# A change to a kernel

A Trainium2 kernel in Tile. Each change is traced through the code before it is run; then its result is given, and at the end why.

## The inputs

From the reference program:

~~~python
kernel_name = 'mk_perceiver_d2_seqx_r4_6a7776'
~~~

The reference program's inputs, by name, type and shape:

~~~text
x: float32 [16, 64, 256]
ctx_1024: float32 [16, 1024, 256]
L0_xattn_Wq: float32 [256, 16, 64]
L0_xattn_bq: float32 [16, 64]
L0_xattn_Wk: float32 [256, 16, 64]
L0_xattn_bk: float32 [16, 64]
L0_xattn_Wv: float32 [256, 16, 64]
L0_xattn_bv: float32 [16, 64]
L0_xattn_Wo: float32 [16, 64, 256]
L0_xattn_bo: float32 [256]
L0_attn_wq: float32 [256, 64]
L0_attn_bq: float32 [64]
L0_attn_wqc: float32 [64, 128]
L0_attn_bqc: float32 [128]
L0_attn_wqr: float32 [256, 128]
L0_attn_bqr: float32 [128]
L0_attn_wkv: float32 [256, 64]
L0_attn_bkv: float32 [64]
L0_attn_wkr: float32 [256, 128]
L0_attn_bkr: float32 [128]
L0_attn_wkc: float32 [64, 128]
L0_attn_bkc: float32 [128]
L0_attn_wv: float32 [64, 256]
L0_attn_bv: float32 [256]
L0_attn_wo: float32 [256, 256]
L0_attn_bo: float32 [256]
L0_ffn_theta: float32 [256, 256]
L0_ffn_phi: float32 [256, 256]
L0_ffn_theta_noise: float32 [256, 256]
L0_ffn_phi_noise: float32 [256, 256]
L1_xattn_gamma_x: float32 [256]
L1_xattn_beta_x: float32 [256]
L1_xattn_gamma_l: float32 [256]
L1_xattn_beta_l: float32 [256]
L1_xattn_Wq: float32 [256, 512]
L1_xattn_Wkv: float32 [256, 1024]
L1_xattn_Wo: float32 [512, 256]
L1_attn_Wq: float32 [256, 1024]
L1_attn_Wk: float32 [256, 1024]
L1_attn_Wv: float32 [256, 1024]
L1_attn_Wpost: float32 [1024, 256]
L1_ffn_Wr: float32 [256, 8]
L1_ffn_W1: float32 [8, 256, 1024]
L1_ffn_W2: float32 [8, 1024, 256]
~~~

## The kernel

This version passes the check below. Parts that the changes do not touch are left out, as marked.

~~~python
from contextlib import ExitStack
import concourse.bass as bass
import concourse.tile as tile
from concourse import mybir
from concourse.masks import make_identity
from concourse._compat import with_exitstack
F32 = mybir.dt.float32
AF = mybir.ActivationFunctionType
ALU = mybir.AluOpType
AX = mybir.AxisListType
P = 128
B, M, D = 16, 64, 256
NTOK = B * M
NT = NTOK // P
NC = D // P
N = 1024
NKT = N // P
EPS = 1e-5
MASKED = -3.0e38
TWO_PI = 6.283185307179586
ROUND = 12582912.0
# ... lines 22 to 28 stand in the diff
NROWB = 2048
A_WQ, A_WKV, A_WQR, A_WQRS, A_WKR, A_WKRS = 0, 64, 128, 256, 384, 512
K2_COS, K2_SIN, K2_CAUSAL, K2_HEAD, K2_HALF = 0, 64, 128, 192, 200
NK2 = 456
K6_TRI, K6_IOTA, K6_COL, K6_DESC, K6_SEL = 0, 128, 256, 257, 265
NK6 = 1289
@with_exitstack
def kernel_body(
    ctx: ExitStack,
# ... lines 38 to 65 left out
):
    nc = tc.nc
    glob = ctx.enter_context(tc.tile_pool(name="glob", bufs=1))
    small = ctx.enter_context(tc.tile_pool(name="small", bufs=4))
    ps = ctx.enter_context(tc.tile_pool(name="ps", bufs=3, space=bass.MemoryType.PSUM))
    xs = glob.tile([P, NT, D], F32, tag="xs", name="xs")
    ident = glob.tile([P, P], F32, tag="ident", name="ident")
    cols = glob.tile([P, NCOL], F32, tag="cols", name="cols")
    eps = glob.tile([P, 1], F32, tag="eps", name="eps")
    cstat = glob.tile([P, B * NKT, 2], F32, tag="cstat", name="cstat")
    cshift, crstd = cstat[:, :, 0], cstat[:, :, 1]
    def bank(shape, name):
        return ps.tile(shape, F32, tag="p", name=name)
    def copy(n, dst, src):
        if n % 2:
            nc.scalar.copy(dst, src)
        else:
            nc.vector.tensor_copy(dst, src)
    def load_weight(pool, w, name):
        t = pool.tile([P, w.shape[0] // P, w.shape[1]], F32, tag="w", name=name)
        nc.gpsimd.dma_start(out=t, in_=w.rearrange("(c p) n -> p c n", p=P))
        return t
# ... lines 88 to 99 stand in the diff
            nc.vector.tensor_scalar(
                dst[:, t, :], src[:, t, :], mv[:, t, 0:1], rstd[:, t : t + 1],
                ALU.subtract, ALU.mult,
            )
    def turn_tile(pool, xn, key, gain=None, shift=None):
        hT = pool.tile([P, NC, P], F32, tag="hT", name=f"hT_{key}")
        pt = bank([P, NC, P], f"lnT_{key}")
        for c in range(NC):
            nc.tensor.transpose(pt[:, c, :], xn[:, 0, c * P : (c + 1) * P], ident)
        if gain is None:
            nc.vector.tensor_copy(hT, pt)
        else:
            for c in range(NC):
                nc.scalar.activation(
                    hT[:, c, :], pt[:, c, :], AF.Identity,
                    bias=cols[:, shift + c : shift + c + 1],
                    scale=cols[:, gain + c : gain + c + 1],
                )
        return hT
    def project_tile(dst, w, w0, m, hT):
        for c in range(NC):
            nc.tensor.matmul(
                dst, lhsT=w[:, c, w0 : w0 + m], rhs=hT[:, c, :],
                start=(c == 0), stop=(c == NC - 1),
            )
    def soft_exp(pool, s, n, key):
        nmax = small.tile([P, 1], F32, tag="nmax", name=f"nmax_{key}")
        nc.vector.tensor_reduce(nmax, s, AX.X, ALU.max, negate=True)
        pr = pool.tile([P, n], F32, tag="pr", name=f"pr_{key}")
        total = small.tile([P, 1], F32, tag="total", name=f"total_{key}")
        nc.scalar.activation(pr, s, AF.Exp, bias=nmax, scale=1.0, accum_out=total)
        return pr, total
    def soft_norm(pr, total, key):
        inv = small.tile([P, 1], F32, tag="inv", name=f"inv_{key}")
        nc.vector.reciprocal(inv, total)
        nc.vector.tensor_scalar(pr, pr, inv, None, ALU.mult)
    wpool = ctx.enter_context(tc.tile_pool(name="wbig", bufs=4))
    stc = ExitStack()
    cpool = stc.enter_context(tc.tile_pool(name="ctx", bufs=6))
    stx = ExitStack()
# ... lines 140 to 147 stand in the diff
        nc.sync.dma_start(
            out=t,
            in_=context[b, h * 512 : (h + 1) * 512, :].rearrange("(t p) d -> p t d", p=P),
        )
# ... lines 152 to 157 stand in the diff
    make_identity(nc, ident)
# ... lines 159 to 166 stand in the diff
    aw2 = side.tile([64, 512], F32, tag="aw2", name="aw2")
    awo = side.tile([P, NC, D], F32, tag="awo", name="awo")
    wcs = side.tile([P, NC, 2, D], F32, tag="wcs", name="f_wcs")
    wqb = side.tile([P, NC, 16], F32, tag="wqb", name="x_wqb")
    bqk = side.tile([P, 16], F32, tag="bqk", name="x_bqk")
# ... lines 172 to 224 stand in the diff
    head = k2[:, K2_HEAD : K2_HEAD + 8].unsqueeze(2).broadcast_to([P, 8, 64])
    def small_stages(t):
        v = {}
        def norm(key):
            v["xn"] = a_one.tile([P, 1, D], F32, tag="xn", name=f"xn_{key}_{t}")
            layer_norm(a_one, xs[:, t : t + 1, :], v["xn"], f"{key}_{t}", 1)
        def turn(key):
            v["hT"] = turn_tile(a_one, v["xn"], f"{key}_{t}")
        def project():
            hT = v["hT"]
# ... lines 235 to 248 left out
            qT = a_one.tile([P, 2, P], F32, tag="qT", name=f"a_qT_{t}")
            kT = a_one.tile([P, 2, P], F32, tag="kT", name=f"a_kT_{t}")
# ... lines 251 to 287 left out
            v["oT"] = a_one.tile([P, 2, P], F32, tag="oT", name=f"a_oT_{t}")
# ... lines 289 to 300 left out
            pr = a_two.tile([P, 8, 64], F32, tag="pr", name=f"a_pr_{t}_{g}")
            nc.vector.scalar_tensor_tensor(pr, sc, 0.25, causal, ALU.mult, ALU.add)
            mx = small.tile([P, 8], F32, tag="mx", name=f"a_mx_{t}_{g}")
# ... lines 304 to 308 left out
            sm = small.tile([P, 8], F32, tag="sm", name=f"a_sm_{t}_{g}")
# ... lines 310 to 313 left out
        def self_turn(g):
            pr = v.pop(("pr", g))
            pt = bank([P, 4, P], f"a_pt_{t}_{g}")
            for j in range(4):
                nc.tensor.transpose(
                    pt[:, j, :], pr[:, 2 * j : 2 * j + 2, :].rearrange("p h k -> p (h k)"), ident
                )
            v["pT", g] = a_one.tile([P, 4, P], F32, tag="pT", name=f"a_pT_{t}_{g}")
            nc.scalar.copy(v["pT", g], pt)
        def self_attend(g):
            pT = v.pop(("pT", g))
            po = bank([P, P], f"a_po_{t}_{g}")
            for u in range(2):
                for j in range(4):
                    f0 = g * P + 32 * j
                    nc.tensor.matmul(
                        po[32 * j : 32 * j + 32, 64 * u : 64 * u + 64],
                        lhsT=v["vm"][:, u, f0 : f0 + 32], rhs=pT[:, j, 64 * u : 64 * u + 64],
                        start=True, stop=True,
                    )
            nc.scalar.copy(v["oT"][:, g, :], po)
# ... lines 335 to 370 left out
    st = ExitStack()
    two = st.enter_context(tc.tile_pool(name="x_two", bufs=2))
    one = st.enter_context(tc.tile_pool(name="x_one", bufs=1))
    ps_s = st.enter_context(tc.tile_pool(name="x_ps_s", bufs=2, space=bass.MemoryType.PSUM))
    ps_o = st.enter_context(tc.tile_pool(name="x_ps_o", bufs=1, space=bass.MemoryType.PSUM))
    NPAIR = 8
    NSTEP = B * NPAIR
    PER_TILE = 2 * NPAIR
    ctxT, qT, qk, kb, pT, acc, pct, oT, probs = {}, {}, {}, {}, {}, {}, {}, {}, {}
    def queries(t, g):
        if g == 0:
            qT[t] = one.tile([P, NPAIR, P], F32, tag="qT", name=f"x_qT_{t}")
        pq = bank([P, 4, P], f"x_pq_{t}_{g}")
        for j in range(4):
            i = 4 * g + j
            for c in range(NC):
                nc.tensor.matmul(
                    pq[:, j, :], lhsT=wq1[:, c, i * P : (i + 1) * P],
                    rhs=hT_x[t][:, c, :],
                    start=(c == 0), stop=(c == NC - 1),
                )
        for j in range(4):
            i = 4 * g + j
            nc.vector.tensor_scalar(
                qT[t][:, i, :], pq[:, j, :], cols[:, C_XBQ + i : C_XBQ + i + 1], 0.125,
                ALU.add, ALU.mult,
            )
    def key_bias(t):
        kb[t] = two.tile([P, 2, NPAIR], F32, tag="kb", name=f"x_kb_{t}")
        pb = bank([P, NPAIR, 2], f"x_pb_{t}")
        for c in range(NC):
            nc.tensor.matmul(
                pb, lhsT=hT_x[t][:, c, :], rhs=wqb[:, c, :],
                start=(c == 0), stop=(c == NC - 1),
            )
        b3 = bqk.rearrange("p (i h) -> p i h", h=2)
        for u in range(2):
            for h in range(2):
                at = slice(64 * u, 64 * u + 64)
                nc.vector.tensor_tensor(
                    kb[t][64 * h : 64 * h + 64, u, :], pb[at, :, h], b3[at, :, h], ALU.add
                )
    def absorb(t, g):
        if g == 0:
            qk[t] = two.tile([P, NC, 2, 16, M], F32, tag="qk", name=f"x_qk_{t}")
        pa = [bank([P, 2, NC, P], f"x_pa_{t}_{g}_{h}") for h in range(2)]
        for j in range(2):
            i = 2 * g + j
            for c in range(NC):
                for h in range(2):
                    r = slice(64 * h, 64 * h + 64)
                    nc.tensor.matmul(
                        pa[h][:, j, c, :], lhsT=wkT1[r, i, c * P : (c + 1) * P],
                        rhs=qT[t][r, i, :], start=True, stop=True,
                    )
        for h in range(2):
            for j in range(2):
                i = 2 * g + j
                copy(
                    h, qk[t][:, :, :, 2 * i + h, :],
                    pa[h][:, j].rearrange("p c (u q) -> p c u q", q=M),
                )
    def turn_context(b, g):
        if g == 0:
            ctxT[b] = two.tile([P, NC, N], F32, tag="ctxT", name=f"ctxT_{b}")
        h, c = g // 2, g % 2
        src = ctx_tiles[b][h]
        pt = bank([P, 4, P], f"ctxT_{b}_{g}")
# ... lines 439 to 448 stand in the diff
        sc = ps_s.tile([P, N], F32, tag="s", name=f"x_s_{s}")
        for n in range(2):
            for c in range(NC):
                nc.tensor.matmul(
                    sc[:, n * 512 : (n + 1) * 512],
# ... lines 454 to 457 left out
        nmax = small.tile([P, 1], F32, tag="nmax", name=f"nmax_x_{s}")
        nc.vector.tensor_reduce(nmax, sc, AX.X, ALU.max, negate=True)
        add = kb[t][:, u, i : i + 1]
        shift = small.tile([P, 1], F32, tag="shift", name=f"shift_x_{s}")
        nc.vector.scalar_tensor_tensor(shift, nmax, add, add, ALU.subtract, ALU.add)
        pr = two.tile([P, N], F32, tag="pr", name=f"pr_x_{s}")
        total = small.tile([P, 1], F32, tag="total", name=f"total_x_{s}")
        nc.scalar.activation(pr, sc, AF.Exp, bias=shift, scale=1.0, accum_out=total)
        probs[s] = pr, total
    def turn_probs(s):
        pr, total = probs.pop(s)
# ... lines 469 to 471 left out
            pT[w] = two.tile([P, NKT, 2, P], F32, tag="pT", name=f"x_pT_{w}")
# ... lines 473 to 482 left out
            pct[t] = one.tile([P, NC, 16, P], F32, tag="pct", name=f"x_pct_{t}")
# ... lines 484 to 495 left out
    def values(t, g):
        if g == 0:
            oT[t] = one.tile([P, NPAIR, P], F32, tag="oT", name=f"x_oT_{t}")
        pv = bank([P, 4, P], f"x_pv_{t}_{g}")
# ... lines 500 to 510 left out
        nc.vector.tensor_tensor(
            oT[t][:, 4 * g : 4 * g + 4, :], pv, bv.unsqueeze(2).broadcast_to([P, 4, P]), ALU.add
        )
    def output(t):
        po = bank([P, D], f"x_out_{t}")
        for i in range(NPAIR):
            nc.tensor.matmul(
                po, lhsT=oT[t][:, i, :], rhs=wo1[:, i, :],
                start=(i == 0), stop=(i == NPAIR - 1),
            )
        nc.vector.tensor_tensor(xs[:, t, :], po, xs[:, t, :], ALU.add)
# ... lines 522 to 536 stand in the diff
        if i == 2 and b + 2 < B:
            ctx_tiles[b + 2] = load_ctx(b + 2)
        if s == NSTEP - PER_TILE + 2:
            wkv4 = load_weight(wpool, l_wkv, "wkv4")
            wqo4 = wpool.tile([P, NC, 1024], F32, tag="w", name="wqo4")
# ... lines 542 to 549 left out
            raw = {hh: load_half(cpool, hh // 2, hh % 2, "l_ctx") for hh in range(2)}
        if s == NSTEP - 6:
            raw[2] = load_half(cpool, 1, 0, "l_ctx")
            inverse_std(crstd, crstd)
            nc.vector.scalar_tensor_tensor(
                cshift, cshift, -1.0, crstd, ALU.mult, ALU.mult
            )
        if s + 1 < NSTEP:
            scores(s + 1)
        turn_probs(s)
        if s >= 2:
# ... lines 561 to 572 stand in the diff
                norm_x(t + 1)
                hT_x[t + 1] = turn_tile(x_h, xn_x.pop(t + 1), f"x_{t + 1}")
            elif at in (7, 8):
                queries(t + 1, at - 7)
            elif at == 9:
                key_bias(t + 1)
            elif 10 <= at < 14:
                absorb(t + 1, at - 10)
    assert not pieces
# ... lines 582 to 586 left out
    pieces = small_stages(NT - 1)
    st.close()
    stx.close()
    with ExitStack() as st:
        one = st.enter_context(tc.tile_pool(name="l_one", bufs=1))
        two = st.enter_context(tc.tile_pool(name="l_two", bufs=2))
        prp = st.enter_context(tc.tile_pool(name="l_pr", bufs=3))
        kp = st.enter_context(tc.tile_pool(name="l_k", bufs=10))
        ps_s = st.enter_context(tc.tile_pool(name="l_ps_s", bufs=2, space=bass.MemoryType.PSUM))
        ps_o = st.enter_context(tc.tile_pool(name="l_ps_o", bufs=1, space=bass.MemoryType.PSUM))
        NPAIR = 4
        NSTEP = B * NPAIR
        NHALF = 2 * B
        PER_TILE = 2 * NPAIR
        k4 = wpool.tile([P, 2, N], F32, tag="w", name="k4")
        nc.sync.dma_start(out=k4, in_=k4_in.rearrange("p (u n) -> p u n", u=2))
        spare = wpool.tile([P, 2, 4, D], F32, tag="w", name="l_ctx_spare")
        wq4 = wqo4[:, 0, :].rearrange("p (c n) -> p c n", c=NC)
        wo4 = wqo4[:, 1, :].rearrange("p (c n) -> p c n", n=D)
        eps2 = one.tile([P, 1], F32, tag="eps2", name="l_eps2")
        nc.gpsimd.memset(eps2, EPS * EPS)
        blx = one.tile([P, NC], F32, tag="blx", name="l_blx")
# ... lines 609 to 615 stand in the diff
                b, h = divmod(hh, 2)
                raw[hh] = load_half(cpool, b, h, "l_ctx", spare[:, hh // 4 % 2] if hh % 4 == 3 else None)
        def normalise(qq):
# ... lines 619 to 621 left out
            for k in (2 * g, 2 * g + 1):
                at = 4 * hh + k
# ... lines 624 to 632 left out
                cnT[hh] = two.tile([P, NC, 512], F32, tag="cnT", name=f"l_cnT_{hh}")
# ... lines 634 to 663 left out
                kr2 = kT[b, i, n] = kp.tile([P, 512], F32, tag="kT", name=f"l_kT_{b}_{i}_{n}")
# ... lines 665 to 692 left out
            xn[t] = two.tile([P, D], F32, tag="xn", name=f"l_xn_{t}")
# ... lines 694 to 700 left out
            hT[t] = one.tile([P, 2, NC, P], F32, tag="hT", name=f"hT_l_{t}")
# ... lines 702 to 710 left out
        def queries(t):
            qT[t] = two.tile([P, NPAIR, P], F32, tag="qT", name=f"l_qT_{t}")
            for w, key in ((wq4, "pq"), (wkv4, "pkl")):
                pq = bank([P, NPAIR, P], f"l_{key}_{t}")
                for i in range(NPAIR):
                    for c in range(NC):
                        nc.tensor.matmul(
                            pq[:, i, :], lhsT=w[:, c, i * P : (i + 1) * P], rhs=hT[t][:, 0, c, :],
                            start=(c == 0), stop=(c == NC - 1),
                        )
                if key == "pq":
                    nc.scalar.mul(qT[t], pq, 0.125)
                else:
                    for h in range(2):
                        r = slice(64 * h, 64 * h + 64)
                        copy(h, klat[r, :, h, :], pq[r])
        def latent_values(t):
            vlat[t] = two.tile([P, 512], F32, tag="vlat", name=f"l_vlat_{t}")
            pv = bank([P, 512], f"l_pvl_{t}")
            for c in range(NC):
                nc.tensor.matmul(
                    pv, lhsT=hT[t][:, 1, c, :], rhs=wkv4[:, c, 512:1024],
# ... lines 733 to 735 left out
        plat = [
            one.tile([P, 2 * NPAIR, P], F32, tag=f"plat{k}", name=f"l_plat_{k}") for k in range(2)
# ... lines 738 to 740 left out
        def scores(w):
            b, g = divmod(w, 2)
            t, u = divmod(b, 2)
            at = slice(u * M, (u + 1) * M)
# ... lines 745 to 763 stand in the diff
            total = small.tile([P, 2], F32, tag="total2", name=f"total_l_{w}")
            totall = small.tile([P, 2], F32, tag="totall", name=f"totall_l_{w}")
            prl = two.tile([P, 2, M], F32, tag="prl", name=f"prl_l_{w}")
            pr = []
            for h in range(2):
                one_h = slice(h, h + 1)
                nc.vector.tensor_reduce(nmax[:, one_h], sc[h], AX.X, ALU.max, negate=True)
                nc.vector.tensor_tensor(nmax[:, one_h], nmax[:, one_h], nmaxl[:, one_h], ALU.min)
                pr.append(prp.tile([P, N], F32, tag="pr", name=f"pr_l_{w}_{h}"))
# ... lines 773 to 780 left out
        def turn_probs(s):
# ... lines 782 to 788 left out
                pT[w] = two.tile([P, NKT, 2, P], F32, tag="pT", name=f"l_pT_{w}")
# ... lines 790 to 796 left out
            if h == 1:
# ... lines 798 to 800 left out
                pt = bank([P, 2, M], f"l_ptl_{w}")
                nc.tensor.transpose(
                    pt.rearrange("p j q -> p (j q)"), prl.rearrange("p h k -> p (h k)"), ident
                )
                for e in range(2):
                    copy(
                        e,
                        plat[t % 2][64 * u : 64 * u + 64, :, u * M : (u + 1) * M].rearrange(
                            "p (i h) q -> p i h q", h=2
                        )[:, 2 * g : 2 * g + 2, e, :],
# ... lines 811 to 835 stand in the diff
            for i in range(NPAIR):
                for c in range(NC + 1):
                    for h in range(2):
                        e0 = i * P + 64 * h
                        slot = 4 * (i // 2) + 2 * h + i % 2
                        nc.tensor.matmul(
                            pv[64 * h : 64 * h + 64, i, :],
                            lhsT=wkv4[:, c, 512 + e0 : 576 + e0] if c < NC
                            else vlat[t][:, e0 : e0 + 64],
# ... lines 845 to 883 left out
        for s in range(NSTEP):
# ... lines 885 to 900 left out
            if t + 1 < NT:
# ... lines 902 to 907 left out
                elif at == 5:
                    queries(t + 1)
                elif at == 6:
                    latent_values(t + 1)
        assert not pieces
        for c in range(NC):
            gather(NSTEP // 2 - 1, c)
        values(NT - 1)
        output(NT - 1)
# ... lines 917 to 1071 stand in the diff
        hot = one.tile([P, NT, NE], F32, tag="hot", name="m_hot")
        nc.vector.tensor_reduce(red, pl, AX.X, ALU.max)
        nc.vector.tensor_tensor(prob, pl, each(red), ALU.subtract)
        nc.scalar.activation(prob, prob, AF.Exp)
        nc.vector.tensor_reduce(red, prob, AX.X, ALU.add)
        nc.vector.reciprocal(red, red)
        nc.vector.tensor_tensor(prob, prob, each(red), ALU.mult)
        nc.vector.tensor_reduce(top, prob, AX.X, ALU.max)
# ... lines 1080 to 1085 left out
        pr = bank([P, NT, NE], "m_rank")
        nc.tensor.matmul(pr, lhsT=k6[:, K6_TRI : K6_TRI + P], rhs=flat, start=True, stop=True)
        pn = bank([P, NT, NE], "m_count")
        nc.tensor.matmul(pn, lhsT=ones, rhs=flat, start=True, stop=True)
        before = one.tile([P, NT, NE], F32, tag="before", name="m_before")
# ... lines 1091 to 1167 left out
def _constants(np):
# ... lines 1169 to 1176 left out
    k2 = np.zeros((P, NK2), f)
# ... lines 1178 to 1186 left out
    k6 = np.zeros((P, NK6), f)
# ... lines 1188 to 1191 left out
    for e in range(8):
        k6[e, K6_SEL + e * P : K6_SEL + (e + 1) * P] = 1.0
    return k2, np.ascontiguousarray(k4), k6
def _layout(np, a):
    def columns(v, n):
        v = np.reshape(v, (-1,))
        return v.reshape(n, -1).T
    def tall(v):
        c = np.zeros((P, 1), np.float32)
        c[: v.size, 0] = v
# ... lines 1202 to 1207 stand in the diff
            columns(a["L0_xattn_bv"], 8),
            tall(a["L0_attn_bq"]),
            tall(a["L0_attn_bkv"]),
# ... lines 1211 to 1214 left out
            tall(a["L0_attn_bkr"]),
            tall(swapped(a["L0_attn_bkr"])),
            columns(a["L1_xattn_gamma_l"], 2),
# ... lines 1218 to 1223 stand in the diff
    rows = np.concatenate(
        [
            a["L0_xattn_bo"],
# ... lines 1227 to 1230 left out
    rowsb = np.concatenate(
        [np.reshape(a["L0_xattn_bk"], (-1,)), np.reshape(a["L0_xattn_bq"], (-1,))]
    )[None, :]
    k2, k4, k6 = _constants(np)
# ... lines 1235 to 1300 left out
~~~

## The check

Each version is built for the chip and then run in the instruction-level simulator with its race detector on. The run must end, and the outputs must be finite and agree with the reference within bounds. A version can fail by a data race, a semaphore race, a deadlock, NaN or inf, wrong values, a read of memory that it has not written, or a refusal by the build. The simulator fills memory that was never written with NaN and refuses most reads of bytes that still belong to an earlier tile. Tile gives a tile its slot at its first write; tiles of one tag take their slots in the order in which the code first writes them, while other ready work may be reordered; a deadlock over slots is found when the kernel is built.

## Change 1, to the kernel above

~~~diff
--- before.py
+++ after.py
@@ -22,7 +22,8 @@
 C_XBQ, C_XBV = 0, 8
 C_BQ, C_BKV, C_BQC, C_BKC, C_BQR, C_BQRS, C_BKR, C_BKRS = range(16, 24)
 C_GL, C_BL, C_GX, C_BX = 24, 26, 28, 30
-NCOL = 32
+C_XBK = 32
+NCOL = 48
 R_XBO, R_BV, R_BO = 0, 256, 512
 NROW = 768
 R_XBK, R_XBQ = 0, 1024
@@ -88,12 +89,12 @@
     def inverse_std(dst, var):
         nc.scalar.activation(dst, var, AF.Sqrt, bias=eps, scale=1.0)
         nc.vector.reciprocal(dst, dst)
-    def layer_norm(pool, src, dst, key, n=NT):
+    def layer_norm(pool, src, dst, key, n=NT, at=lambda ins: ins):
         st = pool.tile([P, n, 6], F32, tag="ln_st", name=f"st_{key}")
         mv = pool.tile([P, n, 2], F32, tag="ln_mv", name=f"mv_{key}")
         rstd = pool.tile([P, n], F32, tag="ln_rstd", name=f"rstd_{key}")
         for t in range(n):
-            nc.vector.bn_stats(st[:, t, :], src[:, t, :])
+            at(nc.vector.bn_stats(st[:, t, :], src[:, t, :]))
             nc.vector.bn_aggr(mv[:, t, :], st[:, t, :])
         inverse_std(rstd, mv[:, :, 1])
         for t in range(n):
@@ -140,8 +141,8 @@
     x_h = stx.enter_context(tc.tile_pool(name="x_h", bufs=2))
     early = ExitStack()
     side = early.enter_context(tc.tile_pool(name="side", bufs=1, side="right"))
-    a_one = early.enter_context(tc.tile_pool(name="a_one", bufs=1, side="right"))
-    a_two = early.enter_context(tc.tile_pool(name="a_two", bufs=2, side="right"))
+    prep = ExitStack()
+    sp = prep.enter_context(tc.tile_pool(name="prep", bufs=1, side="right"))
     def load_half(pool, b, h, name, t=None):
         if t is None:
             t = pool.tile([P, 4, D], F32, tag="ctx", name=f"{name}_{b}_{h}")
@@ -152,6 +153,8 @@
         return t
     def load_ctx(b):
         return [load_half(cpool, b, h, "ctx") for h in range(2)]
+    def pin(ins):
+        return tc.keep_in_program_order(ins)
     x3 = x.rearrange("(t p) d -> p t d", p=P)
     nc.sync.dma_start(out=xs[:, 0, :], in_=x3[:, 0, :])
     nc.sync.dma_start(out=cols, in_=cols_in)
@@ -159,8 +162,12 @@
     nc.gpsimd.memset(eps, EPS)
     wq1 = load_weight(wpool, x_wq, "wq1")
     ctx_tiles = {0: load_ctx(0)}
-    wkT1 = load_weight(wpool, x_wk, "wkT1")
+    wkT1 = wpool.tile([P, 8, D], F32, tag="w", name="wkT1")
+    wk3 = x_wk.rearrange("(c p) n -> p c n", p=P)
+    nc.gpsimd.dma_start(out=wkT1[:, 0:4, :], in_=wk3[:, 0:4, :])
+    nc.sync.dma_start(out=wkT1[:, 4:8, :], in_=wk3[:, 4:8, :])
     nc.sync.dma_start(out=xs[:, 1:, :], in_=x3[:, 1:, :])
+    ctx_tiles[1] = load_ctx(1)
     rows = side.tile([P, NROW], F32, tag="rows", name="rows")
     k2 = side.tile([P, NK2], F32, tag="k2", name="k2")
     aw1 = side.tile([P, NC, 640], F32, tag="aw1", name="aw1")
@@ -172,53 +179,50 @@
     xn_x, hT_x = {}, {}
     def norm_x(t):
         xn_x[t] = x_h.tile([P, 1, D], F32, tag="xn_x", name=f"xn_x_{t}")
-        layer_norm(x_h, xs[:, t : t + 1, :], xn_x[t], f"x_{t}", 1)
-    norm_x(0)
-    hT_x[0] = turn_tile(x_h, xn_x.pop(0), "x_0")
-    with tc.tile_pool(name="x_start", bufs=1) as sp:
-        rowsb = sp.tile([P, NROWB], F32, tag="rowsb", name="rowsb")
-        nc.gpsimd.dma_start(out=rowsb, in_=rowsb_in.broadcast_to([P, NROWB]))
-        wv1 = load_weight(wpool, x_wv, "wv1")
-        ctx_tiles[1] = load_ctx(1)
-        wo1 = load_weight(wpool, x_wo, "wo1")
-        nc.gpsimd.dma_start(out=rows, in_=rows_in.broadcast_to([P, NROW]))
-        nc.gpsimd.dma_start(out=k2, in_=k2_in)
-        nc.gpsimd.dma_start(out=aw1, in_=a_w1.rearrange("(c p) n -> p c n", p=P))
-        nc.gpsimd.dma_start(out=aw2, in_=a_w2)
-        nc.gpsimd.dma_start(out=awo, in_=a_wo.rearrange("(c p) n -> p c n", p=P))
-        fw = sp.tile([P, NC, 4, D], F32, tag="fw", name="fw")
-        nc.gpsimd.dma_start(out=fw, in_=f_w.rearrange("(c p) (k n) -> p c k n", p=P, k=4))
-        prod = sp.tile([P, NC, 1024], F32, tag="prod", name="x_prod")
-        bk_row = rowsb[:, R_XBK : R_XBK + 1024]
-        nc.gpsimd.tensor_tensor(
-            prod, wq1, bk_row.unsqueeze(1).broadcast_to([P, NC, 1024]), ALU.mult
+        layer_norm(x_h, xs[:, t : t + 1, :], xn_x[t], f"x_{t}", 1, pin)
+    rowsb = sp.tile([P, NROWB], F32, tag="rowsb", name="rowsb")
+    nc.gpsimd.dma_start(out=rowsb, in_=rowsb_in.broadcast_to([P, NROWB]))
+    fw = sp.tile([P, NC, 4, D], F32, tag="fw", name="fw")
+    nc.gpsimd.dma_start(out=fw, in_=f_w.rearrange("(c p) (k n) -> p c k n", p=P, k=4))
+    wv1 = load_weight(wpool, x_wv, "wv1")
+    wo1 = load_weight(wpool, x_wo, "wo1")
+    nc.gpsimd.dma_start(out=rows, in_=rows_in.broadcast_to([P, NROW]))
+    nc.gpsimd.dma_start(out=k2, in_=k2_in)
+    nc.gpsimd.dma_start(out=aw1, in_=a_w1.rearrange("(c p) n -> p c n", p=P))
+    nc.gpsimd.dma_start(out=aw2, in_=a_w2)
+    nc.gpsimd.dma_start(out=awo, in_=a_wo.rearrange("(c p) n -> p c n", p=P))
+    def prepare():
+        def bias_weights(k):
+            prod = sp.tile([P, 1024], F32, tag="prod", name=f"x_prod_{k}")
+            bk_row = rowsb[:, R_XBK : R_XBK + 1024]
+            other = wq1[:, k, :] if k < NC else rowsb[:, R_XBQ : R_XBQ + 1024]
+            dst = wqb[:, k, :] if k < NC else bqk
+            pin(nc.gpsimd.tensor_tensor(prod, other, bk_row, ALU.mult))
+            pin(nc.vector.tensor_reduce(dst, prod.rearrange("p (h e) -> p h e", e=64), AX.X, ALU.add))
+            nc.vector.tensor_scalar(dst, dst, 0.125, None, ALU.mult)
+        def forward_weights(c):
+            turns = sp.tile([P, 2, D], F32, tag="turns", name=f"f_turns_{c}")
+            for k in range(2):
+                pin(nc.gpsimd.tensor_tensor(
+                    wcs[:, c, k, :], fw[:, c, 2 * k, :], fw[:, c, 2 * k + 1, :], ALU.add
+                ))
+                nc.gpsimd.tensor_scalar(
+                    turns[:, k, :], wcs[:, c, k, :], 1.0 / TWO_PI, 0.25 if k == 0 else 0.0,
+                    ALU.mult, ALU.add,
+                )
+            nc.gpsimd.tensor_scalar(turns, turns, ROUND, ROUND, ALU.add, ALU.subtract)
+            both = wcs[:, c].rearrange("p k n -> p (k n)")
+            for part in (6.28125, 1.9350051879882812e-03, 3.0199160617950838e-07):
+                pin(nc.vector.scalar_tensor_tensor(
+                    both, turns.rearrange("p k n -> p (k n)"), -part, both, ALU.mult, ALU.add
+                ))
+            nc.gpsimd.tensor_scalar(wcs[:, c, 0, :], wcs[:, c, 0, :], 1.5707963267948966, None, ALU.add)
+            nc.gpsimd.tensor_scalar(wcs[:, c], wcs[:, c], 3.1415925, -3.1415925, ALU.min, ALU.max)
+        return (
+            [lambda k=k: bias_weights(k) for k in range(3)]
+            + [lambda c=c: forward_weights(c) for c in range(NC)]
+            + [lambda: pin(nc.scalar.activation(wcs, wcs, AF.Sin))]
         )
-        nc.vector.tensor_reduce(wqb, prod.rearrange("p c (h e) -> p c h e", e=64), AX.X, ALU.add)
-        prod2 = sp.tile([P, 1024], F32, tag="prod2", name="x_prod2")
-        nc.gpsimd.tensor_tensor(prod2, rowsb[:, R_XBQ : R_XBQ + 1024], bk_row, ALU.mult)
-        nc.vector.tensor_reduce(bqk, prod2.rearrange("p (h e) -> p h e", e=64), AX.X, ALU.add)
-        nc.vector.tensor_scalar(wqb, wqb, 0.125, None, ALU.mult)
-        nc.vector.tensor_scalar(bqk, bqk, 0.125, None, ALU.mult)
-        turns = sp.tile([P, NC, 2, D], F32, tag="turns", name="f_turns")
-        for k in range(2):
-            nc.gpsimd.tensor_tensor(
-                wcs[:, :, k, :], fw[:, :, 2 * k, :], fw[:, :, 2 * k + 1, :], ALU.add
-            )
-            nc.gpsimd.tensor_scalar(
-                turns[:, :, k, :], wcs[:, :, k, :], 1.0 / TWO_PI, 0.25 if k == 0 else 0.0,
-                ALU.mult, ALU.add,
-            )
-        nc.gpsimd.tensor_scalar(turns, turns, ROUND, ROUND, ALU.add, ALU.subtract)
-        for part in (6.28125, 1.9350051879882812e-03, 3.0199160617950838e-07):
-            nc.vector.scalar_tensor_tensor(
-                wcs.rearrange("p c k n -> p (c k n)"), turns.rearrange("p c k n -> p (c k n)"),
-                -part, wcs.rearrange("p c k n -> p (c k n)"), ALU.mult, ALU.add,
-            )
-        nc.gpsimd.tensor_scalar(
-            wcs[:, :, 0, :], wcs[:, :, 0, :], 1.5707963267948966, None, ALU.add
-        )
-        nc.gpsimd.tensor_scalar(wcs, wcs, 3.1415925, -3.1415925, ALU.min, ALU.max)
-        nc.scalar.activation(wcs, wcs, AF.Sin)
     cos = k2[:, K2_COS : K2_COS + 64].unsqueeze(1).broadcast_to([P, 2, 64])
     sin = k2[:, K2_SIN : K2_SIN + 64].unsqueeze(1).broadcast_to([P, 2, 64])
     causal = k2[:, K2_CAUSAL : K2_CAUSAL + 64].unsqueeze(1).broadcast_to([P, 8, 64])
@@ -439,10 +443,10 @@
         for k in range(4):
             nc.tensor.transpose(pt[:, k, :], src[:, k, c * P : (c + 1) * P], ident)
         copy(g, ctxT[b][:, c, h * 512 : (h + 1) * 512], pt.rearrange("p k t -> p (k t)"))
-        for k in (2 * c, 2 * c + 1):
-            stt = small.tile([P, 6], F32, tag="cst", name=f"cst_{b}_{h}_{k}")
-            nc.vector.bn_stats(stt, src[:, k, :])
-            nc.vector.bn_aggr(cstat[:, b * NKT + 4 * h + k, :], stt)
+    def context_stats(b, k):
+        stt = small.tile([P, 6], F32, tag="cst", name=f"cst_{b}_{k}")
+        pin(nc.vector.bn_stats(stt, ctx_tiles[b][k // 4][:, k % 4, :]))
+        nc.vector.bn_aggr(cstat[:, b * NKT + k, :], stt)
     def scores(s):
         b, i = divmod(s, NPAIR)
         t, u = divmod(b, 2)
@@ -522,15 +526,33 @@
         nc.gpsimd.tensor_tensor(
             xs[:, t, :], xs[:, t, :], rows[:, R_XBO : R_XBO + D], ALU.add
         )
-    for g in range(2):
-        queries(0, g)
+    def first_bias(g):
+        if g == 0:
+            kb[0] = two.tile([P, 2, NPAIR], F32, tag="kb", name="x_kb_0")
+        i0 = 4 * g
+        pb = bank([P, 4, 2], f"x_pb_0_{g}")
+        for j in range(4):
+            at = C_XBK + 2 * (i0 + j)
+            nc.tensor.matmul(
+                pb[:, j, :], lhsT=qT[0][:, i0 + j, :], rhs=cols[:, at : at + 2],
+                start=True, stop=True,
+            )
+        for u in range(2):
+            for h in range(2):
+                nc.vector.tensor_copy(
+                    kb[0][64 * h : 64 * h + 64, u, i0 : i0 + 4], pb[64 * u : 64 * u + 64, :, h]
+                )
+    norm_x(0)
+    hT_x[0] = turn_tile(x_h, xn_x.pop(0), "x_0")
+    queries(0, 0)
     for g in range(4):
         turn_context(0, g)
-    for g in range(4):
-        absorb(0, g)
-    key_bias(0)
+    absorb(0, 0)
+    absorb(0, 1)
+    first_bias(0)
     scores(0)
-    pieces = []
+    queries(0, 1)
+    pieces = prepare()
     for s in range(NSTEP):
         b, i = divmod(s, NPAIR)
         t, at = divmod(s, PER_TILE)
@@ -561,12 +583,26 @@
             gather((s - 2) // 2, s % 2)
         if b + 1 < B and i % 2 == 0:
             turn_context(b + 1, i // 2)
+        if b == 0:
+            context_stats(0, i)
+        if b + 1 < B:
+            for k in (i,) if b else range(2 * i - 8, 2 * i - 6) if i >= 4 else ():
+                context_stats(b + 1, k)
+        if s < 2:
+            absorb(0, 2 + s)
+        if s == 1:
+            first_bias(1)
         if t and at in (2, 3):
             values(t - 1, at - 2)
         if t and at == 4:
             output(t - 1)
+            assert not pieces
+            if t == 1:
+                prep.close()
+                a_one = early.enter_context(tc.tile_pool(name="a_one", bufs=1, side="right"))
+                a_two = early.enter_context(tc.tile_pool(name="a_two", bufs=2, side="right"))
             pieces = small_stages(t - 1)
-        elif pieces:
+        elif pieces and s > 1:
             pieces.pop(0)()
         if t + 1 < NT:
             if at == 5:
@@ -609,7 +645,7 @@
         nc.vector.tensor_tensor(
             blx, cols[:, C_BL : C_BL + NC], cols[:, C_BX : C_BX + NC], ALU.subtract
         )
-        cnT, kT, qT, vlat, pT, acc, pct, oT, probs = ({} for _ in range(9))
+        cnT, kT, qT, vlat, pT, pct, oT, probs = ({} for _ in range(8))
         xn, hT = {}, {}
         def fetch(hh):
             if hh not in raw and hh < NHALF:
@@ -745,19 +781,19 @@
             sc = [ps_s.tile([P, N], F32, tag="s", name=f"l_s_{w}_{h}") for h in range(2)]
             sl = bank([P, 2, M], f"l_sl_{w}")
             for j in range(2):
-                nc.tensor.matmul(
+                pin(nc.tensor.matmul(
                     sl[64 * j : 64 * j + 64], lhsT=qT[t][:, 2 * g + j, at],
                     rhs=klat[:, 2 * g + j, :, at], start=True, stop=True,
-                )
+                ))
             for n in range(2):
                 for j in range(2):
                     k = kT.pop((b, 2 * g + j, n))
                     for h in range(2):
                         r = slice(64 * h, 64 * h + 64)
-                        nc.tensor.matmul(
+                        pin(nc.tensor.matmul(
                             sc[h][64 * j : 64 * j + 64, n * 512 : (n + 1) * 512],
                             lhsT=qT[t][r, 2 * g + j, at], rhs=k[r, :], start=True, stop=True,
-                        )
+                        ))
             nmax = small.tile([P, 2], F32, tag="nmax2", name=f"nmax_l_{w}")
             nmaxl = small.tile([P, 2], F32, tag="nmaxl", name=f"nmaxl_l_{w}")
             nc.vector.tensor_reduce(nmaxl, sl, AX.X, ALU.max, negate=True)
@@ -811,25 +847,25 @@
                         pt[64 * e : 64 * e + 64],
                     )
                 del probs[w]
+        sums = ps_o.tile([P, NC, 4, M], F32, tag="o", name="l_po")
         def gather(w, c):
             b, g = divmod(w, 2)
             t, u = divmod(b, 2)
             if w % 4 == 0 and c == 0:
                 pct[t] = one.tile([P, NC, 8, P], F32, tag="pct", name=f"l_pct_{t}")
-            if c == 0:
-                acc[w] = ps_o.tile([P, NC, 4, M], F32, tag="o", name=f"l_po_{w}")
+            acc = sums[:, c]
             f = slice(c * P, (c + 1) * P)
             for k in range(NKT):
                 nc.tensor.matmul(
-                    acc[w][:, c], lhsT=raw[2 * b + k // 4][:, k % 4, f], rhs=pT[w][:, k],
+                    acc, lhsT=raw[2 * b + k // 4][:, k % 4, f], rhs=pT[w][:, k],
                     start=(k == 0), stop=(k == NKT - 1),
                 )
             nc.scalar.activation(
-                pct[t][:, c, 4 * g : 4 * g + 4, u * M : (u + 1) * M], acc[w][:, c], AF.Identity,
+                pct[t][:, c, 4 * g : 4 * g + 4, u * M : (u + 1) * M], acc, AF.Identity,
                 scale=cols[:, C_GX + c : C_GX + c + 1],
             )
             if c == NC - 1:
-                del pT[w], acc[w]
+                del pT[w]
         def values(t):
             oT[t] = one.tile([P, NPAIR, P], F32, tag="oT", name=f"l_oT_{t}")
             pv = bank([P, NPAIR, P], f"l_pv_{t}")
@@ -917,155 +953,162 @@
     early.close()
     stc.close()
     stw = ctx.enter_context(ExitStack())
-    wq5 = load_weight(wpool, s_wq, "wq5")
-    wk5 = load_weight(wpool, s_wk, "wk5")
-    wv5 = load_weight(wpool, s_wv, "wv5")
-    wo5 = load_weight(wpool, s_wo, "wo5")
-    hT = stw.enter_context(tc.tile_pool(name="hT", bufs=1)).tile([P, NC, NTOK], F32, tag="hT", name="hT")
-    def transpose_tokens(src, key):
-        for n in range(2):
-            for c in range(NC):
-                pt = bank([P, 4, P], f"lnT_{key}_{n}_{c}")
-                for k in range(4):
-                    nc.tensor.transpose(
-                        pt[:, k, :], src[:, 4 * n + k, c * P : (c + 1) * P], ident
-                    )
-                copy(c, hT[:, c, n * 512 : (n + 1) * 512], pt.rearrange("p k t -> p (k t)"))
-    def project(dst, w, w0, m, rhs_n):
-        for c in range(NC):
-            nc.tensor.matmul(
-                dst, lhsT=w[:, c, w0 : w0 + m], rhs=hT[:, c, rhs_n * 512 : (rhs_n + 1) * 512],
-                start=(c == 0), stop=(c == NC - 1),
-            )
-    with ExitStack() as st:
-        one = st.enter_context(tc.tile_pool(name="s_one", bufs=1))
-        two = st.enter_context(tc.tile_pool(name="s_two", bufs=2))
-        ps_s = st.enter_context(tc.tile_pool(name="s_ps_s", bufs=1, space=bass.MemoryType.PSUM))
-        NPAIR = 8
-        xn = one.tile([P, NT, D], F32, tag="xn", name="xn5")
-        layer_norm(one, xs, xn, "s")
-        transpose_tokens(xn, "s")
-        qbd = one.tile([P, NPAIR, 8, P], F32, tag="qbd", name="s_qbd")
-        nc.gpsimd.memset(qbd, 0.0)
-        oT = one.tile([P, NPAIR, NTOK], F32, tag="oT", name="s_oT")
-        scored = {}
-        def projections(n):
-            kT = one.tile([P, NPAIR, 512], F32, tag="kT", name=f"s_kT_{n}")
-            v = one.tile([P, 4, 1024], F32, tag="v", name=f"s_v_{n}")
-            for i in range(NPAIR):
-                pq = bank([P, 512], f"s_pq_{n}_{i}")
-                project(pq, wq5, i * P, P, n)
-                for h in range(2):
-                    r = slice(64 * h, 64 * h + 64)
-                    copy(h, qbd[r, i, :, r], pq[r].rearrange("p (b q) -> p b q", q=M))
-                pk = bank([P, 512], f"s_pk_{n}_{i}")
-                project(pk, wk5, i * P, P, n)
-                nc.vector.tensor_scalar(kT[:, i, :], pk, 0.125, None, ALU.mult)
-            for k in range(4):
-                t = 4 * n + k
-                for j in range(2):
-                    pv = bank([P, 512], f"s_pv_{n}_{k}_{j}")
-                    for c in range(NC):
-                        nc.tensor.matmul(
-                            pv, lhsT=hT[:, c, t * P : (t + 1) * P],
-                            rhs=wv5[:, c, j * 512 : (j + 1) * 512],
-                            start=(c == 0), stop=(c == NC - 1),
-                        )
-                    nc.scalar.copy(v[:, k, j * 512 : (j + 1) * 512], pv)
-            return kT, v
-        def self_scores(t, kT):
-            k = t % 4
-            sc = ps_s.tile([P, 1536], F32, tag="s", name=f"s_s_{t}")
-            s3 = sc[:, :1024].rearrange("p (a k) -> p a k", k=M)
-            for i in range(NPAIR):
-                for u in range(2):
-                    nc.tensor.matmul(
-                        s3[:, 2 * i + u, :], lhsT=qbd[:, i, 2 * k + u, :],
-                        rhs=kT[:, i, k * P + u * M : k * P + (u + 1) * M], start=True, stop=True,
-                    )
-            mx = small.tile([P, 16], F32, tag="mx16", name=f"s_mx_{t}")
-            nc.vector.tensor_reduce(mx, s3, AX.X, ALU.max)
-            pr = two.tile([P, 16, M], F32, tag="pr", name=f"s_pr_{t}")
-            nc.vector.tensor_tensor(
-                pr, s3, mx.unsqueeze(2).broadcast_to([P, 16, M]), ALU.subtract
-            )
-            nc.scalar.activation(pr, pr, AF.Exp)
-            scored[t] = pr
-        def self_attend(t, v):
-            k = t % 4
-            pr = scored.pop(t)
-            sm = small.tile([P, 16], F32, tag="sm16", name=f"s_sm_{t}")
-            nc.vector.tensor_reduce(sm, pr, AX.X, ALU.add)
-            nc.vector.reciprocal(sm, sm)
-            nc.vector.tensor_tensor(pr, pr, sm.unsqueeze(2).broadcast_to([P, 16, M]), ALU.mult)
-            for g in range(2):
-                pt = bank([P, 4, P], f"s_pt_{t}_{g}")
-                for j in range(4):
-                    i = 4 * g + j
-                    nc.tensor.transpose(
-                        pt[:, j, :], pr[:, 2 * i : 2 * i + 2, :].rearrange("p u k -> p (u k)"), ident
-                    )
-                pT = two.tile([P, 4, P], F32, tag="pT", name=f"s_pT_{t}_{g}")
-                copy(g, pT, pt)
-                for u in range(2):
-                    r = slice(64 * u, 64 * u + 64)
-                    po = bank([P, 4, P], f"s_po_{t}_{g}_{u}")
-                    for j in range(4):
-                        i = 4 * g + j
-                        nc.tensor.matmul(
-                            po[:, j, :], lhsT=v[r, k, i * P : (i + 1) * P], rhs=pT[r, j, :],
-                            start=True, stop=True,
-                        )
-                    q0 = t * P + u * M
-                    for h in range(2):
-                        e = slice(64 * h, 64 * h + 64)
-                        copy(h, oT[e, 4 * g : 4 * g + 4, q0 : q0 + M], po[e, :, e])
-        for n in range(2):
-            kT, v = projections(n)
-            self_scores(4 * n, kT)
-            for t in range(4 * n, 4 * n + 4):
-                if t + 1 < 4 * n + 4:
-                    self_scores(t + 1, kT)
-                self_attend(t, v)
-        for i in range(NPAIR):
-            nc.scalar.activation(oT[:, i, :], oT[:, i, :], AF.Gelu)
-        for t in range(NT):
-            po = bank([P, D], f"s_out_{t}")
-            for i in range(NPAIR):
-                nc.tensor.matmul(
-                    po, lhsT=oT[:, i, t * P : (t + 1) * P], rhs=wo5[:, i, :],
-                    start=(i == 0), stop=(i == NPAIR - 1),
-                )
-            nc.vector.tensor_tensor(xn[:, t, :], po, xn[:, t, :], ALU.add)
-            nc.gpsimd.tensor_tensor(xs[:, t, :], xs[:, t, :], xn[:, t, :], ALU.add)
     NE, FF = m_w1.shape[0], m_w1.shape[2]
     NF = FF // P
     CAP = NTOK // NE
     assert CAP == P
+    late = stw.enter_context(tc.tile_pool(name="m_early", bufs=1))
+    xn_m = late.tile([P, NT, D], F32, tag="xn", name="xn6")
+    logits = late.tile([P, NT, NE], F32, tag="logits", name="m_logits")
+    k6 = late.tile([P, NK6], F32, tag="k6", name="k6")
+    wr = late.tile([P, NC, NE], F32, tag="wr", name="wr")
+    with ExitStack() as st:
+        wq5 = load_weight(wpool, s_wq, "wq5")
+        wk5 = load_weight(wpool, s_wk, "wk5")
+        wv5 = load_weight(wpool, s_wv, "wv5")
+        wo5 = load_weight(wpool, s_wo, "wo5")
+        nc.sync.dma_start(out=k6, in_=k6_in)
+        nc.sync.dma_start(out=wr, in_=m_wr.rearrange("(c p) n -> p c n", p=P))
+        two = st.enter_context(tc.tile_pool(name="s_two", bufs=2))
+        ps_s = st.enter_context(tc.tile_pool(name="s_ps_s", bufs=2, space=bass.MemoryType.PSUM))
+        ps_o = st.enter_context(tc.tile_pool(name="s_ps_o", bufs=2, space=bass.MemoryType.PSUM))
+        NPAIR = 8
+        xn, hT, qT, kT, vs, sc, prs, pTs, oT = ({} for _ in range(9))
+        def norm(t):
+            xn[t] = two.tile([P, 1, D], F32, tag="xn", name=f"s_xn_{t}")
+            layer_norm(two, xs[:, t : t + 1, :], xn[t], f"s_{t}", 1)
+        def turn(t):
+            hT[t] = turn_tile(two, xn[t], f"s_{t}")
+        def heads(t, w, dst, g, key, scale):
+            if g == 0:
+                dst[t] = two.tile([P, NPAIR, P], F32, tag=key, name=f"s_{key}_{t}")
+            pq = bank([P, 4, P], f"s_p{key}_{t}_{g}")
+            for j in range(4):
+                project_tile(pq[:, j, :], w, (4 * g + j) * P, P, hT[t])
+            if scale is None:
+                nc.vector.tensor_copy(dst[t][:, 4 * g : 4 * g + 4, :], pq)
+            else:
+                nc.scalar.mul(dst[t][:, 4 * g : 4 * g + 4, :], pq, scale)
+        def self_values(t, j):
+            if j == 0:
+                vs[t] = two.tile([P, 1024], F32, tag="v", name=f"s_v_{t}")
+            pv = bank([P, 512], f"s_pv_{t}_{j}")
+            for c in range(NC):
+                nc.tensor.matmul(
+                    pv, lhsT=hT[t][:, c, :], rhs=wv5[:, c, j * 512 : (j + 1) * 512],
+                    start=(c == 0), stop=(c == NC - 1),
+                )
+            copy(j, vs[t][:, j * 512 : (j + 1) * 512], pv)
+        def self_scores(t):
+            s2 = [ps_s.tile([P, 4, 2, M], F32, tag="s", name=f"s_s_{t}_{h}") for h in range(2)]
+            for g in range(4):
+                for u in range(2):
+                    at = slice(u * M, (u + 1) * M)
+                    for j in range(2):
+                        for h in range(2):
+                            r = slice(64 * h, 64 * h + 64)
+                            nc.tensor.matmul(
+                                s2[h][64 * j : 64 * j + 64, g, u, :],
+                                lhsT=qT[t][r, 2 * g + j, at], rhs=kT[t][r, 2 * g + j, at],
+                                start=True, stop=True,
+                            )
+            prs[t] = []
+            for h in range(2):
+                s3 = s2[h].rearrange("p g u k -> p (g u) k")
+                mx = small.tile([P, 8], F32, tag="mx", name=f"s_mx_{t}_{h}")
+                nc.vector.tensor_reduce(mx, s3, AX.X, ALU.max)
+                pr = two.tile([P, 8, M], F32, tag=f"pr{h}", name=f"s_pr_{t}_{h}")
+                nc.vector.tensor_tensor(
+                    pr, s3, mx.unsqueeze(2).broadcast_to([P, 8, M]), ALU.subtract
+                )
+                nc.scalar.activation(pr, pr, AF.Exp)
+                sm = small.tile([P, 8], F32, tag="sm", name=f"s_sm_{t}_{h}")
+                nc.vector.tensor_reduce(sm, pr, AX.X, ALU.add)
+                nc.vector.reciprocal(sm, sm)
+                nc.gpsimd.tensor_tensor(
+                    pr, pr, sm.unsqueeze(2).broadcast_to([P, 8, M]), ALU.mult
+                )
+                prs[t].append(pr)
+        def self_turn(t, h):
+            pt = bank([P, 4, P], f"s_pt_{t}_{h}")
+            for g in range(4):
+                nc.tensor.transpose(
+                    pt[:, g, :], prs[t][h][:, 2 * g : 2 * g + 2, :].rearrange("p u k -> p (u k)"), ident
+                )
+            pTs[t, h] = two.tile([P, 4, P], F32, tag=f"pT{h}", name=f"s_pT_{t}_{h}")
+            copy(h, pTs[t, h], pt)
+        def self_attend(t):
+            po = [ps_o.tile([P, NPAIR, M], F32, tag="o", name=f"s_po_{t}_{u}") for u in range(2)]
+            for i in range(NPAIR):
+                for h in range(2):
+                    for u in range(2):
+                        r = slice(64 * u, 64 * u + 64)
+                        e0 = (2 * i + h) * M
+                        nc.tensor.matmul(
+                            po[u][64 * h : 64 * h + 64, i, :], lhsT=vs[t][r, e0 : e0 + M],
+                            rhs=pTs[t, h][r, i // 2, (i % 2) * M : (i % 2) * M + M],
+                            start=True, stop=True,
+                        )
+            oT[t] = two.tile([P, NPAIR, P], F32, tag="oT", name=f"s_oT_{t}")
+            for u in range(2):
+                nc.scalar.activation(oT[t][:, :, u * M : (u + 1) * M], po[u], AF.Gelu)
+        def self_output(t):
+            po = bank([P, D], f"s_out_{t}")
+            for i in range(NPAIR):
+                nc.tensor.matmul(
+                    po, lhsT=oT[t][:, i, :], rhs=wo5[:, i, :],
+                    start=(i == 0), stop=(i == NPAIR - 1),
+                )
+            nc.vector.tensor_tensor(xn[t][:, 0, :], po, xn[t][:, 0, :], ALU.add)
+            nc.gpsimd.tensor_tensor(xs[:, t, :], xs[:, t, :], xn[t][:, 0, :], ALU.add)
+            layer_norm(two, xs[:, t : t + 1, :], xn_m[:, t : t + 1, :], f"m_{t}", 1)
+        def route(t):
+            hm = turn_tile(two, xn_m[:, t : t + 1, :], f"m_{t}")
+            pl = bank([P, NE], f"m_logits_{t}")
+            for c in range(NC):
+                nc.tensor.matmul(
+                    pl, lhsT=hm[:, c, :], rhs=wr[:, c, :], start=(c == 0), stop=(c == NC - 1)
+                )
+            nc.vector.tensor_copy(logits[:, t, :], pl)
+        norm(0)
+        turn(0)
+        for t in range(NT + 2):
+            if t < NT:
+                heads(t, wq5, qT, 0, "q", 0.125)
+                heads(t, wk5, kT, 0, "k", None)
+            if 1 <= t <= NT:
+                self_turn(t - 1, 0)
+            if t < NT:
+                heads(t, wq5, qT, 1, "q", 0.125)
+                heads(t, wk5, kT, 1, "k", None)
+            if 1 <= t <= NT:
+                self_turn(t - 1, 1)
+            if t < NT:
+                self_values(t, 0)
+            if 1 <= t <= NT:
+                self_attend(t - 1)
+            if t < NT:
+                self_values(t, 1)
+                self_scores(t)
+            if t + 1 < NT:
+                norm(t + 1)
+            if 1 <= t <= NT:
+                self_output(t - 1)
+            if t + 1 < NT:
+                turn(t + 1)
+            if t >= 2:
+                route(t - 2)
     def load_expert(e):
         return load_weight(wpool, m_w1[e], f"w1_{e}"), load_weight(wpool, m_w2[e], f"w2_{e}")
     with ExitStack() as st:
         one = st.enter_context(tc.tile_pool(name="m_one", bufs=1))
         two = st.enter_context(tc.tile_pool(name="m_two", bufs=2))
-        k6 = one.tile([P, NK6], F32, tag="k6", name="k6")
-        nc.sync.dma_start(out=k6, in_=k6_in)
-        wr = one.tile([P, NC, NE], F32, tag="wr", name="wr")
-        nc.sync.dma_start(out=wr, in_=m_wr.rearrange("(c p) n -> p c n", p=P))
         experts = {e: load_expert(e) for e in range(2)}
         ones = one.tile([P, P], F32, tag="ones", name="ones")
         nc.gpsimd.memset(ones, 1.0)
-        xn = one.tile([P, NT, D], F32, tag="xn", name="xn6")
-        layer_norm(one, xs, xn, "m")
-        transpose_tokens(xn, "m")
+        xn, pl = xn_m, logits
         def each(ap):
             return ap.unsqueeze(2).broadcast_to([P, NT, NE])
-        pl = bank([P, NT, NE], "m_logits")
-        for t in range(NT):
-            for c in range(NC):
-                nc.tensor.matmul(
-                    pl[:, t, :], lhsT=hT[:, c, t * P : (t + 1) * P], rhs=wr[:, c, :],
-                    start=(c == 0), stop=(c == NC - 1),
-                )
         red = one.tile([P, NT], F32, tag="red", name="m_red")
         prob = one.tile([P, NT, NE], F32, tag="prob", name="m_prob")
         top = one.tile([P, NT], F32, tag="top", name="m_top")
@@ -1202,6 +1245,9 @@
         return c
     def swapped(w):
         return np.concatenate([w[..., P // 2 :], w[..., : P // 2]], axis=-1)
+    bk = np.zeros((P, 8, 2), np.float32)
+    for h in range(2):
+        bk[64 * h : 64 * h + 64, :, h] = a["L0_xattn_bk"].reshape(8, 2, 64)[:, h, :].T
     cols = np.concatenate(
         [
             columns(a["L0_xattn_bq"], 8),
@@ -1218,6 +1264,7 @@
             columns(a["L1_xattn_beta_l"], 2),
             columns(a["L1_xattn_gamma_x"], 2),
             columns(a["L1_xattn_beta_x"], 2),
+            bk.reshape(P, 16),
         ],
         axis=1,
     )
~~~

### Trace

1. Hunks in order.
- Constants: `C_XBK = 32`, `NCOL = 48`; `cols` grows by 16 columns.
- `layer_norm` gains a hook `at`.
- Pools: `prep` takes the right side before `a_one`/`a_two`; `pin` is added.
- Loads: `wkT1` arrives by two DMAs, and `ctx_tiles[1]` loads earlier.
- `prepare()` turns the weight preparation into six pieces.
- `context_stats` leaves `turn_context`.
- `first_bias` builds `kb[0]`; the start of the first attention is reordered, and pools are swapped at `t == 1`.
- Latent scores: matmuls pinned. `gather` uses one PSUM tile, `sums`.
- Fifth stage: rewritten per token tile, with routing moved in from the expert stage.
- Layout: `bk` columns appended.

2. Columns. `bk` is [128, 8, 2] and reshapes to 16 columns with index 2i+h, after `C_BX = 30` and its two columns, so they start at 32 and end at 48 = `NCOL`. Row 64h+e, column 2i+h holds the key bias of pair i, head h; the other half is 0. `first_bias` multiplies `qT[0]`, already (q + bias)·0.125, by these. That equals `key_bias`, whose weights are `wq1`·bk summed and scaled by 0.125. Both put `pb[64u.., i, h]` at `kb[64h.., u, i]`. The values agree.

3. Is anything in the first attention read before it is written? `queries(0, 0)` gives pairs 0-3; `absorb(0, 0)` and `absorb(0, 1)` use just those; `first_bias(0)` fills `kb` 0-3; `scores(0)` uses pair 0. In the loop `scores(s + 1)` precedes the absorbs: s=0 scores pair 1, then `absorb(0, 2)`; s=1 scores pair 2, then `absorb(0, 3)` and `first_bias(1)`; s=3 scores pair 4, already there. `queries(0, 1)` ran before the loop. Every read has its writer earlier.

4. Pieces. `elif pieces and s > 1` pops at s=2..7: three `bias_weights`, two `forward_weights`, one Sin. `key_bias(1)` at s=9 needs `wqb` and `bqk`, finished at s=4. At s=20 `assert not pieces` holds, `prep.close()` runs, and `a_one`/`a_two` are made before `small_stages(0)` uses them. For later t, fifteen pops lie between assignments; the last set in the loop has 11 and the unchanged `assert not pieces` already demanded that this suffice. Splitting per c leaves the arithmetic as before: `prod` [P, 1024] reduces to 16, `both` is 512 contiguous columns.

5. Context statistics. At b=0, `context_stats(0, i)` covers k=0..7; i=4..7 covers k=0,1 through 6,7 of context 1. For b=1..14, `context_stats(b + 1, i)` covers contexts 2..15. Context b+1 was loaded at step i=2 of b-1. The last is emitted at s=119 and `inverse_std(crstd, crstd)` comes at s=122. Slots: six halves are three contexts; `load_ctx(b + 2)` at s=8b+2 needs context b-1 free, whose last gather is issued at s=8b+1. The count closes.

6. Could the pins make a cycle? The pinned DVE instructions are `bn_stats`, the `prod` reduce and the `scalar_tensor_tensor` parts. Each depends on DMAs or on instructions earlier in the code (`prod` and `turns` have one slot, but their previous readers come earlier). Pinned PE matmuls in the latent scores wait for slots whose readers belong to the previous call. Program order satisfies them all.

7. SBUF while `prep` and the x pools are both open, bytes per partition. `glob` 8192+512+192+32+1024 = 9952. `wbig` 32768. `ctx` 24576. `x_h` 2·2144 = 4288. `side` 3072+1824+5120+2048+2048+4096+128+64 = 18400. `x_two` 2·(64+16384+8192+4096+8192) = 73856. `x_one` 4096+16384+4096 = 24576. `prep` 8192+8192+4096+2048 = 22528. `small`: eleven visible tags at 4·32 = 1408. The sum is 212352; the Trainium skill's SBUF page gives about 208 KiB usable on trn2. It fits by about 500 bytes, three more `small` tags. Some lines that may declare such tags are left out, so this is tight and not fully provable. The change also removes `mx16` and `sm16`, 512 bytes of `small`.

8. `sums` is [P, 2, 4, 64], 512 fp32, one bank. Groups c=0 and c=1 run one after the other; a later `start=True` clears bits and not data, as the PSUM page says. ScalarE reading half 0 while PE writes half 1 is one tensor in one bank, which Tile serializes. No collision.

9. Fifth stage, PSUM: `ps` 3 banks, `s_ps_s` 2, `s_ps_o` 2, seven of eight. `self_scores` has row tile h writing `s2[h]`, `self_attend` row tile u writing `po[u]`: different row tiles never share a bank, the hazard the PSUM page names. Values: pair 2g+j, head h goes to partitions 64j, column block (g, u). The transpose gives (u k) by (j q), and `pTs[t, h][r, i // 2, (i % 2) * M ...]` picks g and j. Output rows 64h+e of pair i match `wo5[:, i, :]`. The 0.125 moves from k to q, with the same product.

10. Is there a deadlock over `xn`, two slots? At t=1 `norm(2)` writes a third tile while `self_output(0)`, later in the code, still uses `xn[0]`. The blocked write is the final `tensor_scalar` of `norm(2)`. Up to its last use of `xn[0]`, `self_output(0)` needs `oT[0]`, a bank and `xn[0]`, nothing from `norm(2)`. Its `ln_st`, `ln_mv` and `ln_rstd` tiles take slots of `norm(1)`, already done. None of these is pinned, so ready work passes the blocked write, `xn[0]` is released, and `norm(2)` continues. The same holds at t=7 with `norm(8)` absent. Tag `hT` runs h2, h3, m0, h4, m1: each slot's earlier readers precede its new write.

11. Routing: `route(t - 2)` for t=2..9 fills all eight `logits` rows, and `self_output(7)` at t=8 precedes `route(7)`. `pl` is now SBUF and legal for every reader printed. Lines 1091 to 1167 are left out; whether they use the old `hT` is not visible.

12. Weighing: no printed line gives a wrong value, a race or an early read. The riskiest points are the space margin of about 500 bytes and the `xn` slot in step 10, closed because `self_output(0)`, up to its last use of `xn[0]`, is independent of `norm(2)`. The forecast is a pass; a build refusal for space or a slot deadlock would be the next most likely outcomes.

Verdict before the run: it passes the check (chance of passing: 68 in 100).

### Result

The version passed the check. It also gave the right result on a Trainium2 chip.

## Why change 1 passed

A near version read memory that it had not written, or went out of bounds:

~~~text
RuntimeError: Attempt to read data for sbuf tensor cstat_68 (id: 10) accessed memory that's partially uninitialized
~~~

From that version to this one:

~~~diff
--- before.py
+++ after.py
@@ -584,5 +584,9 @@
         if b + 1 < B and i % 2 == 0:
             turn_context(b + 1, i // 2)
-        context_stats(b, i)
+        if b == 0:
+            context_stats(0, i)
+        if b + 1 < B:
+            for k in (i,) if b else range(2 * i - 8, 2 * i - 6) if i >= 4 else ():
+                context_stats(b + 1, k)
         if s < 2:
             absorb(0, 2 + s)
~~~

The near version broke at the coverage of `cstat`. `inverse_std(crstd, crstd)` runs over all 128 columns at `s == NSTEP - 6`, that is s=122, so each column needs its `bn_aggr` earlier in the code.

The change moved the statistics out of `turn_context`, which worked one context ahead. The near version called only `context_stats(b, i)`. For b=15 that writes k=0 and 1 at s=120 and 121, while k=2 comes later in step 122 than the read, and k=3 to 7 come at s=123 to 127. Six columns were therefore unwritten when the Sqrt read them. The message names this: `cstat_68`, "partially uninitialized".

The lines that keep it right are `for k in (i,) if b else range(2 * i - 8, 2 * i - 6) if i >= 4 else ():` and `context_stats(b + 1, k)`. With `if b == 0:` covering context 0, contexts 0 and 1 are finished at s=7, and context 15 at s=119, three steps before the read.

The rule comes from the check and the message: bytes must be written before they are read. Tile orders a read behind writes already issued in the code, not behind later ones.

The trace in hindsight. The forecast was right. Step 5 decided it: the last statistics are "emitted at s=119" and `inverse_std` comes at s=122. Both numbers recount, and the near version fails at just that point, though step 12 ranked the space margin and the `xn` slot as riskier.

No step's conclusion is found false. Step 6 is loose in one place: `sl` is a `bank` tile of tag `p`, so the earlier readers of its slot need not belong to the previous `scores` call, though they still stand earlier in the code. Step 7's sum recounts to 212352 bytes, about 500 under the limit, but it left open whether left-out lines declare more `small` tags; the pass settles that it fits. Step 10 relied on ready work passing a blocked write; the pass settles that no slot deadlock arises. Step 11 left open whether hidden lines use the old `hT`; the build and the right values settle that.

To carry over. When per-step writes that fill a shared statistics tile are moved to another place in a software-pipelined loop, compute the step of the last column's write and compare it with the step and code position of the first whole-tile read.
